# A change to a kernel

A Trainium2 kernel in raw Bass. Each change is traced through the code before it is run; then its result is given, and at the end why.

## The inputs

From the reference program:

~~~python
kernel_name = 'mk_recurrent_d1_jaxref_r8_3ea9d3'
~~~

The reference program's inputs, by name, type and shape:

~~~text
L0_attn_x: float32 [4, 512, 128]
L0_attn_Wq: float32 [8, 128, 128]
L0_attn_Wk: float32 [8, 128, 128]
L0_attn_Wv: float32 [8, 128, 128]
L0_ffn_ln_g: float32 [128]
L0_ffn_ln_b: float32 [128]
L0_ffn_w_qkv: float32 [3072, 128]
L0_ffn_w_lo: float32 [128, 1024]
L0_ffn_rt_q: float32 [2, 128]
L0_ffn_rt_kv: float32 [2, 128]
L0_ffn_qnorm_g: float32 [2, 128]
L0_ffn_cnorm_g: float32 [2, 128]
L0_ffn_null_kv: float32 [2, 2, 16, 1, 64]
L0_ffn_w_q: float32 [2, 1024, 128]
L0_ffn_w_kv: float32 [2, 2048, 128]
L0_ffn_w_out: float32 [2, 128, 1024]
~~~

## The kernel

This version passes the check below. Parts that the changes do not touch are left out, as marked.

~~~python
from contextlib import ExitStack
import numpy as np
import concourse.bass as bass
from concourse import mybir
P = 128
B, N, D = 4, 512, 128
BLK = N // P
NB = B * BLK
HA = 8
DH = 64
H = 16
PAIRS = H // 2
W = 64
NW = N // W
ON_ACT = (3, 4)
WQ = NW - 1
G = 2
NQ, NKV = 32, 128
# ... lines 19 to 25 stand in the diff
TAKEN = -3.0e38
EPS = [max(4.0 * 0.7**i, 0.03) for i in range(NITER + 1)]
LOWEST = -87.33655
SCALE = DH**-0.5
UNITS = 4
# ... lines 31 to 35 left out
def kv_row(w, g, b):
    return (w - KV_W0) * G * B + g * B + b
def q_row(w, g, b):
    return w * G * B + g * B + b
def shape_constants():
    f = np.float32
    c = {}
    c["ident"] = np.eye(P, dtype=f)
    i = np.arange(P)
# ... lines 45 to 47 left out
    cos, sin = np.cos(ang).astype(f), np.sin(ang).astype(f)
    c["cos"] = np.tile(cos.T, (P // (DH // 2), 1))
    c["sin"] = np.tile(sin.T, (P // (DH // 2), 1))
    q, odd = np.arange(P)[:, None] % W, np.arange(P)[:, None] // W == 1
    col = np.arange(BLK * P)[None, :]
    k, i, late = col % W, col // P, col % P // W == 1
    own = late == odd
    see = np.where(own, k <= q, k >= q) & ~(~odd & late & (i == 0))
    c["window"] = np.where(see, 0.0, NEG).astype(f)
    rmask = np.zeros((P, CTX), f)
    rinvk = np.ones((P, 1), f)
    half = np.zeros((P, 3), f)
    for g in range(G):
        for b in range(B):
            for w in range(KV_W0, WQ):
                rmask[kv_row(w, g, b), W * (w + 1):] = NEG
                rinvk[kv_row(w, g, b)] = 1.0 / (NKV * 9.0 / 8.0)
            for w in range(WQ):
                r = Q_AT + q_row(w, g, b)
                rmask[r, W:] = NEG
                rinvk[r] = 1.0 / (NQ * 9.0 / 8.0)
                odd = (w + 1) % 2
                half[r] = [NQ * odd, 1 - odd, odd]
# ... lines 71 to 82 stand in the diff
        def sb(name, shape, dt=F32):
            return ctx.enter_context(nc.sbuf_tensor(name, shape, dt))
        def sem(name):
            return ctx.enter_context(nc.semaphore(name))
        x = sb("x", [P, NB, D])
        xhat = sb("xhat", [P, NB, D])
        G2 = sb("G2", [P, G * H, D])
        W2C = sb("W2C", [P, G * H, D])
        sT = sb("sT", [P, B, N])
        loc = sb("loc", [P, B, N])
        ident = sb("ident", [P, P])
        identb = sb("identb", [P, P], BF16)
        causal = sb("causal", [P, P])
        zerob = sb("zerob", [P, N], BF16)
        cos = sb("cos", [P, N])
        sin = sb("sin", [P, N])
        windowf = sb("windowf", [P, BLK * P])
        windowb = sb("windowb", [P, BLK * P], BF16)
        windowx = sb("windowx", [P, BLK * P], BF16)
        rmask = sb("rmask", [P, CTX])
# ... lines 103 to 109 stand in the diff
        lnb = sb("lnb", [P, 1])
        qg = sb("qg", [P, G])
        nkv = sb("nkv", [P, 2, G, PAIRS])
# ... lines 113 to 120 left out
        RS = sb("RS", [P, CTX])
        RU = sb("RU", [P, CTX])
        RE = sb("RE", [P, CTX])
        rsmax = sb("rsmax", [P, 1])
        rm = sb("rm", [P, 1])
        rna = sb("rna", [P, 1])
        rsum = sb("rsum", [P, 1])
# ... lines 128 to 135 stand in the diff
        rcnt = sb("rcnt", [P, BLK, B])
        EARLY = 14848
        early = sb("early", [P, EARLY])
        STAGE = 13824
        stage = sb("stage", [P, STAGE])
        def part(region, at, shape):
            size = int(np.prod(shape))
            names = "abcdef"[:len(shape)]
            v = region[:, at:at + size]
            if len(shape) == 1:
                return v, at + size
            spec = f"p ({' '.join(names)}) -> p {' '.join(names)}"
            return v.rearrange(spec, **{n: s for n, s in zip(names, shape)}), at + size
        o = 0
        xnT, o = part(early, o, [B, N])
        xlnT, o = part(early, o, [B, N])
# ... lines 152 to 169 left out
        before_routed = o
        nkb, o = part(stage, o, [G, PAIRS, H])
        nvb, o = part(stage, o, [G, PAIRS, H])
        routed_weights = o
# ... lines 174 to 176 left out
        co, o = part(stage, o, [G * PAIRS, D])
        assert o <= STAGE, o
# ... lines 179 to 184 left out
        yT, o = part(stage, o, [2, N])
        vN, o = part(stage, o, [2, BLK, D])
        simA, o = part(stage, o, [2, 3, N])
        assert o <= before_routed, o
        end_of_a = o
        o = 0
        pB, o = part(stage, o, [2, NW, P])
        pTB, o = part(stage, o, [NW, P])
        vS, o = part(stage, o, [2, BLK, P])
        vB, o = part(stage, o, [2, BLK, P])
        assert o <= before_routed, o
# ... lines 196 to 201 stand in the diff
        assert o <= EARLY, o
        nmB = sb("nmB", [P, 2, NW])
        rsB = sb("rsB", [P, 2, NW])
# ... lines 205 to 208 left out
        U, o = part(early, o, [WQ, H, NQ])
        assert o <= dead_in_b - PAIRS * D, o
        OHQ, o = part(early, dead_in_b, [NB, P])
        assert o <= after_b, o
        axC, o = part(early, after_b, [H, WQ, NQ])
        pTC, o = part(early, o, [2, 4 * P])
        assert o <= EARLY, o
        o = 0
        oT, o = part(stage, o, [B, BLK, G, W])
        OHS, o = part(stage, o, [2, BLK, P])
# ... lines 219 to 232 stand in the diff
        pnC = sb("pnC", [P, WQ * 4])
        rsC = sb("rsC", [P, 3, 4])
        riC = sb("riC", [P, WQ * 4])
        pnall = sb("pnall", [P, WQ * 4])
        pn16 = sb("pn16", [P, WQ * 4, 4])
        pnT = sb("pnT", [H, WQ * NQ])
        ps = ctx.enter_context(nc.psum_tensor("ps", [P, 8, N], F32))
# ... lines 240 to 254 left out
        s_xhat = sem("s_xhat")
# ... lines 256 to 260 left out
        w_in = sem("w_in")
# ... lines 262 to 276 left out
        codes = sem("codes")
        qk_out = sem("qk_out")
        roped = sem("roped")
# ... lines 280 to 295 left out
        loc_in = sem("loc_in")
# ... lines 297 to 300 left out
        qsel_in = sem("qsel_in")
        oT_zero = sem("oT_zero")
        u_out = sem("u_out")
        u_act = sem("u_act")
# ... lines 305 to 312 stand in the diff
        csim_out = sem("csim_out")
        cmax_in = sem("cmax_in")
        cexp_in = sem("cexp_in")
# ... lines 316 to 318 left out
        cax_out = sem("cax_out")
# ... lines 320 to 334 left out
        def at_least(eng, s, n):
            if not isinstance(n, int) or n > 0:
                eng.wait_ge(s, n)
# ... lines 338 to 349 left out
        LAST = (G - 1, B - 1, G * B - 1)
# ... lines 351 to 355 left out
        STEP_HEADS = NITER // UNITS
        NU = B * PAIRS
        NG = NU // 2
# ... lines 359 to 361 left out
        W_NULL, W_W2C = 2 * UNITS, 2 * UNITS + 1
        @block.sync
        def _(sp):
            xv = dram["x"].rearrange("b (k p) d -> p (b k) d", p=P)
            for b in range(B):
                sp.dma_start(x[:, b * BLK:(b + 1) * BLK, :], xv[:, b * BLK:(b + 1) * BLK, :]).then_inc(s_x[b], 16)
            sp.dma_start(aq[:], dram["Wq"].rearrange("h e d -> e h d")).then_inc(s_wa, 16)
            sp.dma_start(ak[:], dram["Wk"].rearrange("h e d -> e h d")).then_inc(s_wa, 16)
            sp.dma_start(ident[:], dram["ident"]).then_inc(s_ident, 16)
            sp.dma_start(bv, dram["bv"]).then_inc(s_wb, 16)
            sp.dma_start(bo, dram["bo"]).then_inc(s_wb, 16)
            sp.dma_start(rtq[:], dram["rt_q"]).then_inc(s_const, 16)
            sp.dma_start(rtk[:], dram["rt_kv"]).then_inc(s_const, 16)
            sp.dma_start(lng[:], dram["ln_g"]).then_inc(s_const, 16)
            sp.dma_start(lnb[:], dram["ln_b"]).then_inc(s_const, 16)
# ... lines 377 to 389 stand in the diff
                    for h in range(2):
                        at, to = W * a + DH // 2 * h, DH * h + DH // 2 * f
                        sp.dma_start(qkT[to:to + DH // 2, j % 2, qk, a, :],
                                     rot[at:at + DH // 2, qk, f, :]).then_inc(qk_placed[qk][a], 16)
            for j in range(NG):
                if j >= 2:
                    for h in range(2):
                        sp.wait_ge(sim_out[h], 4 * (j - 1))
# ... lines 398 to 400 left out
            for b in range(B):
                sp.wait_ge(res_in, b + 1)
                sp.dma_start(ov[:, b * BLK:(b + 1) * BLK, :], res[:, b * BLK:(b + 1) * BLK, :]).then_inc(s_out, 16)
            sp.wait_ge(s_out, 16 * B)
        @block.gpsimd
        def _(pool):
# ... lines 407 to 414 left out
            for w in range(KV_W0, WQ):
                for g in range(G):
                    at = kv_row(w, g, 0)
# ... lines 418 to 420 left out
            for w in range(WQ):
                for g in range(G):
                    at = w * B * Q_ROWS + q_row(w, g, 0)
                    last = pool.tensor_copy(flat[:, at:at + (B - 1) * (Q_ROWS + 1) + 1:Q_ROWS + 1],
                                            rtq[:, g:g + 1].broadcast_to([P, B]))
            pool.drain()
            pool.tensor_copy(identb[:], ident[:]).then_inc(s_rt, 1)
            for i, t in enumerate((nkb, nvb)):
                for hf in range(2):
                    rows = slice(hf * DH, (hf + 1) * DH)
                    pool.drain()
                    for g in range(G):
                        flat = t[rows, g].rearrange("p a b -> p (a b)")
                        last = pool.tensor_copy(flat[:, hf::H + 2], nkv[rows, i, g, :])
            last.then_inc(s_null, 1)
            pool.drain()
            pool.memset(zerob[:], 0.0)
            pool.tensor_copy(windowb[:], windowf[:]).then_inc(s_bf, 1)
            pool.wait_ge(prep_in, J_GA + 2)
            def head(h):
                at_least(pool, y_out, 4 * h)
                pool.tensor_copy(gscr[:], GA[:, h, :]).then_inc(g_loaded, 1)
# ... lines 443 to 452 left out
            def add(s):
                k, qk = s % 2, s % 2
                pool.wait_ge(sT_in, 2 if s == 0 else B)
                pool.wait_ge(roped, s + 1)
# ... lines 457 to 459 left out
                for f in range(2):
# ... lines 461 to 464 left out
                    pool.tensor_tensor(to, a, b, (ALU.subtract, ALU.add)[f]).then_inc(rot_in, 1)
# ... lines 466 to 473 left out
            def pick_columns(b):
                if b == 0:
                    pool.wait_ge(qcode_in, 1)
                for j in range(BLK):
                    for g in range(G):
                        r = g * B + b
# ... lines 480 to 485 stand in the diff
            pool.memset(vS[W:P, :, 0, :], 0.0).then_inc(vS_zero, 1)
            pool.drain()
            add(1)
# ... lines 489 to 494 stand in the diff
                if u + 4 < NU:
# ... lines 496 to 519 stand in the diff
                pool.wait_ge(ft_in, 3 * b + 3)
                pool.tensor_tensor(sN[:, b % 2].rearrange("p j n -> p (j n)"),
                                   sN[:, b % 2].rearrange("p j n -> p (j n)"),
                                   yN[:, b % 2].rearrange("p j n -> p (j n)"), ALU.mult).then_inc(sy_ready, 1)
        @block.tensor
        def _(pe):
            def bank(i, n=1):
                return ps[:, i] if n == 1 else ps[:, i:i + n]
            def job(k):
                at_least(pe, prep_in, k - 3)
                return bank(4 + k % 4)
            def product(to, j, lhs, rhs):
                for k in range(4):
                    h = 8 * (j // 2) + 2 * k + j % 2
                    rows = slice(DH * (h % 2), DH * (h % 2 + 1))
                    t = pe.matmul(to[:, k * D:(k + 1) * D], lhs[rows, h // 2, :], rhs[rows, h // 2, :],
# ... lines 536 to 583 left out
            def a_y(h, b, jobs=0):
# ... lines 585 to 587 left out
                if jobs:
                    pe.wait_ge(w_in, min(jobs, W_W2C + W2C_IN_A))
# ... lines 590 to 637 left out
            def score_weights(job, prior):
# ... lines 639 to 642 left out
                for k in range(4):
                    for j, i in ((job, 7), (job + 1, 3)):
                        h = 8 * (j // 2) + 2 * k + j % 2
                        rows = slice(DH * (h % 2), DH * (h % 2 + 1))
# ... lines 647 to 652 left out
            def b_project(s):
                j, qk = divmod(s, 2)
                b, p = divmod(2 * j, PAIRS)
                if s > 0:
                    pe.wait_ge(roped, s)
# ... lines 658 to 662 left out
            def head(h, first, last):
                for b in range(UNITS):
                    nh, nb = (h, b + 1) if b < UNITS - 1 else (h + 1, 0)
                    more = not (last and b == UNITS - 1)
                    at = W_W2C + 2 * b
                    jobs = (at, at + 1) if last and 2 * b < W2C_IN_A else ()
                    ready = (0, 4, 6, 8)[b] if first else 0
                    a_scores(h, b, 0)
                    if b > 0:
                        a_sums(h, b - 1, 2)
                    elif not first:
                        a_sums(h - 1, UNITS - 1, 2)
                    if last and b > 0:
                        close(b - 1)
                    if not more:
                        pe.wait_ge(s_wq, 1)
                        pe.wait_ge(sT_in, 2)
                        b_project(0)
                    if more:
                        a_y(nh, nb, ready if first else at if last and b > 0 else W_NULL + 1)
                    a_scores(h, b, 1)
                    if more and (jobs or first):
                        a_v(nh, nb)
                    if first and b == B - 1:
                        clear_sums(b)
                    a_sums(h, b, 0)
                    if first:
                        if b == 0:
                            score_weights(0, prior=4 * h + b + 2)
                    elif jobs and more:
                        weights(jobs[0], prior=4 * h + b + 2)
                    elif more:
                        a_v(nh, nb)
                    a_scores(h, b, 2)
                    a_sums(h, b, 1)
                    if jobs and more:
                        weights(jobs[1], prior=4 * h + b + 2)
                    if first and b < UNITS - 1:
                        score_weights(2 * b + 2, prior=4 * h + b + 2)
                    if first and b == UNITS - 1:
                        weights(W_NULL, prior=4 * h + b + 2)
            sweep(pe, HA, head)
            b_project(1)
# ... lines 706 to 717 stand in the diff
                pe.transpose(ps[:, 5, 0:Q_ROWS], qhalf[rows, :], ident[rows, rows]).then_inc(code_out, 1)
            def b_values(u):
                b, p = divmod(u, PAIRS)
                if u == 0:
                    pe.wait_ge(sT_in, UNITS - 1)
# ... lines 723 to 728 left out
            def b_scores(u):
                if u > 0:
                    pe.wait_ge(exp_in, 2 * u)
                for h, odd in ((0, 0), (1, 1), (0, 1), (1, 0)):
                    rows = slice(DH * h, DH * (h + 1))
                    pe.matmul(ps[W * odd:W * (odd + 1), 4 + h, :], identb[rows, rows],
                              (windowb if odd == h else windowx)[rows, :], start=True, stop=True)
# ... lines 736 to 740 left out
                for i in range(BLK):
                    for h, odd in ((0, 0), (1, 1), (0, 1), (1, 0)):
                        rows = slice(DH * h, DH * (h + 1))
# ... lines 744 to 753 left out
            def b_turn_probs(u):
                pe.wait_ge(vB_in, min(u + 2, NU))
# ... lines 756 to 762 left out
            def b_mix(u):
# ... lines 764 to 767 left out
                for i in range(BLK):
                    for odd in range(2):
                        w = 2 * i + odd
                        for h in range(2):
                            rows = slice(DH * h, DH * (h + 1))
# ... lines 773 to 776 left out
            def b_out(u):
                b, p = divmod(u, PAIRS)
                if p == 0 and b > 0:
                    pe.wait_ge(loc_in, b)
                pe.wait_ge(ax_in, u + 1)
                pe.matmul(bank(7), bo[:, p, :], axB[:, u % 2, :], start=(p == 0), stop=(p == PAIRS - 1)).then_inc(out_done, 1)
            def pick_queries(b):
                pe.wait_ge(ohq_in, b + 1)
                if b < 2:
                    pe.wait_ge(roped, NU)
                else:
                    pe.wait_ge(qsel_in, b - 1)
# ... lines 789 to 792 left out
            def late_weights(n):
                for j in (n, n + 1):
                    pe.wait_ge(w_in, W_W2C + max(j - 1, W2C_IN_A))
                    product(bank(6 + j % 2), j, cv, co).then_inc(w_out, 1)
            pe.wait_ge(v_in, UNITS * HA)
# ... lines 798 to 806 left out
            pe.wait_ge(w_in, W_W2C + 8)
            pe.wait_ge(vS_zero, 1)
            pe.wait_ge(s_swapped, 2)
            for u in range(NU):
# ... lines 811 to 817 left out
                if u + 1 < NU:
                    b_values(u + 1)
                if u + 4 < NU:
                    b_project(u + 4)
                elif u + 2 >= NU:
                    at = 2 * (u + 2 - NU)
                    pick_queries(at)
# ... lines 825 to 844 stand in the diff
                elif s == 0:
                    at_least(pe, cout_in, it - 1)
                for i in range(2):
                    t = pe.matmul(ps[:, s % 2, i * WQ * NQ:(i + 1) * WQ * NQ], G2[:, g * H + 2 * s + i, :],
                                  qsel[:, g, bass.ds(b, 1), NQ:].rearrange("p o n -> p (o n)"),
                                  start=True, stop=True)
                t.then_inc(u_out, 1)
            def nulls():
                for g in range(G):
                    for b in range(B):
                        for hf in range(2):
                            n = min(P, (WQ - 4 * hf) * NQ)
                            at = (g * B * 2 + b * 2 + hf) * H
                            t = pe.matmul(ps[0:n, 5, at:at + H], qsel[:, g, b, NQ + hf * P:NQ + hf * P + n], NK[:, g, :],
                                          start=True, stop=True)
                t.then_inc(null_out, 1)
            def scores(it, w):
                k, n = max(w - 1, 0), (W if w == 0 else P)
                pe.wait_ge(xt_in, it * 6 + k + 1)
# ... lines 864 to 881 left out
            def mix(it, w):
                n = W if w == 0 else P
                pe.wait_ge(cpT_in, it * WQ + w + 1)
                at_least(pe, cax_in, it * WQ + w)
                pe.matmul(ps[:, 2, :], XN[0:n, max(w - 1, 0), :], pTC[0:n, w % 2, :],
                          start=True, stop=True).then_inc(cax_out, 1)
            def null_probs(it):
                pe.wait_ge(pn16_in, it + 1)
                for w in range(WQ):
                    t = pe.matmul(ps[0:H, 1, 256 + w * NQ:256 + (w + 1) * NQ],
                                  pn16[:, 4 * w:4 * w + 4, :].rearrange("p a b -> p (a b)"), fold[:],
                                  start=True, stop=True)
                t.then_inc(pnT_out, 1)
            def project(g, it, part):
                if part == 0:
                    pe.wait_ge(cax_in, it * WQ + WQ)
                for h in range(part * H // 2, (part + 1) * H // 2):
                    pe.matmul(ps[:, 0, 0:WQ * NQ], W2C[:, g * H + h, :],
                              axC[:, h].rearrange("p w q -> p (w q)"), start=(h == 0), stop=False)
                if part == 1:
                    pe.wait_ge(pnT_in, it + 1)
                    pe.matmul(ps[:, 0, 0:WQ * NQ], NV[:, g, :], pnT[:], start=False, stop=True).then_inc(cout_out, 1)
# ... lines 904 to 910 stand in the diff
                expand(g, b, it, 0)
                expand(g, b, it, 1)
                if before:
# ... lines 914 to 916 left out
                turn(it, 0)
                expand(g, b, it, 2)
                if before:
                    mix(pit, 4)
                expand(g, b, it, 3)
                if before:
                    turn_probs(pit, 6)
                else:
# ... lines 925 to 931 stand in the diff
                turn(it, 1)
                expand(g, b, it, 6)
                expand(g, b, it, 7)
                if before:
# ... lines 936 to 942 stand in the diff
                if before:
                    project(pg, pit, 0)
                else:
                    pe.wait_ge(loc_in, B)
                scores(it, 2)
                if before:
                    null_probs(pit)
                turn_probs(it, 0)
# ... lines 951 to 958 stand in the diff
                    turn_probs(it, w + 1)
                    mix(it, w)
            sequences(pe, sequence)
            def turn_back(b, early=True, late=True):
                at_least(pe, ft_in, 3 * b)
                if early:
                    for j in range(BLK):
                        to = slice(j * P, (j + 1) * P)
                        t = pe.transpose(ps[:, 4, to], OHQ[:, b * BLK + j, :], ident[:])
                    t.then_inc(ft_out, 1)
                    for j in range(BLK):
                        to = slice(j * P, (j + 1) * P)
                        t = pe.transpose(ps[:, 7, to], sT[:, b, to], ident[:])
                    t.then_inc(ft_out, 1)
                if late:
                    for j in range(BLK):
                        to = slice(j * P, (j + 1) * P)
                        t = pe.transpose(ps[:, 6, to], oT[:, b, j].rearrange("p g s -> p (g s)"), ident[:])
# ... lines 977 to 985 left out
            g, _, it = LAST
# ... lines 987 to 1005 left out
        def _(act):
# ... lines 1007 to 1014 left out
            def evacuate(j0, n, to):
                for j in range(n):
                    act.activation(to[:, 4 * j:4 * j + 4, :], job(j0 + j).rearrange("p (a b) -> p a b", b=D),
                                   ACT.Copy).then_inc(prep_in, 1)
            def by_half(to, j):
                at = 8 * (j // 2) + j % 2
# ... lines 1021 to 1028 left out
            for b in range(B):
                act.activation(xnT[:, b, :], job(J_XNT + b), ACT.Copy).then_inc(prep_in, 1)
# ... lines 1031 to 1035 left out
            def descend(i, first=False):
# ... lines 1037 to 1041 left out
                act.activation(rln[:], rsum[:], ACT.Ln, scale=rinvk[:, 0:1]).then_inc(r_l, 1)
            def a_y(h, b):
                act.wait_ge(y_out, 4 * h + b + 1)
                act.activation(yT[:, b % 2, :], ps[:, 7, :], ACT.Copy).then_inc(y_in, 1)
            def a_relu(h, b, s):
                act.wait_ge(sc_out, 3 * (4 * h + b) + s + 1)
                n = (N, 2 * P)[s - 1]
                act.activation(simA[:, b % 2, s, 0:n], ps[:, 4 + s, 0:n], ACT.Relu,
                               scale=1.0 / N).then_inc(relu_in, 1)
            def weights(job, at=7):
# ... lines 1052 to 1061 left out
                t.then_inc(w_in, 1)
            a_y(0, 0)
            def head(h, first=False, last=False, steps=False, jobs=None):
                for b in range(UNITS):
                    if not (last and b == UNITS - 1):
                        a_y(*((h, b + 1) if b < UNITS - 1 else (h + 1, 0)))
                    busy = jobs is not None and not (last and 2 * b >= W2C_IN_A)
                    a_relu(h, b, 1)
                    if first and b == 0:
                        weights(0)
                        weights(1, 3)
                    elif busy and not first:
                        weights(jobs + 2 * b)
                    a_relu(h, b, 2)
                    if steps:
                        descend(4 * h + b, first=(first and b == 0))
                    if first and b < UNITS - 1:
                        weights(2 * b + 2)
                        weights(2 * b + 3, 3)
                    elif busy and not first:
                        weights(jobs + 2 * b + 1)
                if jobs == 0:
                    weights(W_NULL)
# ... lines 1085 to 1090 left out
            def b_exp(u, h):
# ... lines 1092 to 1094 left out
                for i in range(BLK):
                    at = BLK * h + i
# ... lines 1097 to 1099 left out
            def b_probs(u):
                for h in range(2):
                    act.wait_ge(pT_out, 2 * u + h + 1)
                    act.activation(pTB[:, BLK * h:BLK * (h + 1)], ps[:, 2 + h].rearrange("p (i n) -> p i n", n=P),
                                   ACT.Copy).then_inc(pT_in, 1)
            def b_mixed(u):
# ... lines 1106 to 1108 left out
                act.activation(axB[:, u % 2, :], ps[:, 6, :], ACT.Copy).then_inc(ax_in, 1)
            def b_valued(u):
                act.wait_ge(vB_out, u + 1)
                act.activation(vB[:, u % 2], ps[:, 2, :].rearrange("p (k d) -> p k d", d=P), ACT.Copy).then_inc(vB_in, 1)
            def b_local(b):
                act.wait_ge(out_done, PAIRS * (b + 1))
                act.activation(loc[:, b, :], ps[:, 7, :], ACT.Copy).then_inc(loc_in, 1)
            act.preload_act_table_set("exp_and_others")
            b_valued(0)
            for j in range(W2C_IN_A, 8):
                weights(W_W2C + j, 6 + j % 2)
            for u in range(NU):
# ... lines 1121 to 1125 left out
                    b_mixed(u - 1)
                if u + 1 < NU:
                    b_valued(u + 1)
# ... lines 1129 to 1140 stand in the diff
                               ps[:, 0, 0:2 * WQ * NQ].rearrange("p (h w q) -> p h w q", h=2, q=NQ),
                               ACT.Copy, scale=cgs[:, g:g + 1]).then_inc(u_act, 1)
            def probs(it, w):
# ... lines 1144 to 1149 left out
            def probs_turned(it, w):
                n = W if w == 0 else P
                act.wait_ge(cpT_out, it * WQ + w + 1)
                at_least(act, cax_out, it * WQ + w - 1)
                act.activation(pTC[0:n, w % 2, :], ps[0:n, 3, :], ACT.Copy).then_inc(cpT_in, 1)
            def mixed(it, w):
                act.wait_ge(cax_out, it * WQ + w + 1)
                act.activation(axC[:, :, w, :], ps[:, 2, :].rearrange("p (h q) -> p h q", q=NQ),
                               ACT.Copy).then_inc(cax_in, 1)
            def projected(g, b, it):
                act.wait_ge(cout_out, it + 1)
                act.activation(oT[:, bass.ds(b, 1), 0, g, NQ:].rearrange("p o s -> p (o s)"), ps[:, 0, 0:NQ], ACT.Copy)
                act.activation(oT[:, bass.ds(b, 1), 1:, g, :].rearrange("p o j s -> p (o j) s"),
                               ps[:, 0, NQ:WQ * NQ].rearrange("p (j s) -> p j s", s=W),
                               ACT.Copy).then_inc(cout_in, 1)
# ... lines 1165 to 1171 stand in the diff
                turned(it, 0)
                expanded(g, it, 2)
                if before:
                    mixed(before[2], 4)
# ... lines 1176 to 1182 stand in the diff
                expanded(g, it, 6)
                if before:
# ... lines 1185 to 1191 stand in the diff
                probs(it, 2)
                if before:
                    projected(*before)
# ... lines 1195 to 1202 stand in the diff
                        turned(it, w + 3)
                    if w + 1 in ON_ACT:
                        probs_turned(it, w + 1)
                    probs(it, w + 3)
            sequences(act, sequence)
            def turned_back(b, parts=(0, 1, 2)):
                for i in parts:
                    t, k = ((OHS, 4), (sN, 7), (oN, 6))[i]
                    act.wait_ge(ft_out, 3 * b + i + 1)
                    if i == 0:
                        at_least(act, fin_out, b - 1)
                    if i == 1:
                        at_least(act, res_in, b - 1)
                    act.activation(t[:, b % 2], ps[:, k, :].rearrange("p (j n) -> p j n", j=BLK),
                                   ACT.Copy).then_inc(ft_in, 1)
            def exps(b):
                act.wait_ge(y_ready, b + 1)
                at_least(act, res_in, b - 1)
                act.activation(eN[:, b % 2], yN[:, b % 2], ACT.Tanh).then_inc(e_ready, 1)
# ... lines 1222 to 1238 left out
        def _(dve):
# ... lines 1240 to 1257 left out
            dve.tensor_scalar(var3[:, 0, :], mv[:, :, 1], 1e-5, None, ALU.add).then_inc(s_var, 1)
# ... lines 1259 to 1270 left out
            dve.tensor_scalar(var3[:, 2, :], tmp3[:, 0, :], 1e-24 / D, 2.0**40, ALU.max, ALU.mult).then_inc(s_var, 1)
# ... lines 1272 to 1279 left out
            t.then_inc(s_xhat, 1)
# ... lines 1281 to 1283 left out
            qrows = slice(Q_AT, Q_AT + Q_ROWS)
# ... lines 1285 to 1297 left out
            def descend(i):
# ... lines 1299 to 1301 left out
                dve.tensor_scalar(RU[:], RS[:], rna[:, 0:1], rm[:, 0:1], ALU.min, ALU.subtract).then_inc(r_u, 1)
            def pick(rows, n):
                dve.max(rm8[rows, :], RU[rows, 0:n])
                dve.drain()
                dve.match_replace(RU[rows, 0:n], rm8[rows, :], RU[rows, 0:n], TAKEN)
                dve.drain()
# ... lines 1308 to 1310 left out
            def a_diag(h, b):
                dve.wait_ge(sc_out, 3 * (4 * h + b) + 1)
                blocks = lambda t: t.rearrange("p (m n) -> p m n", n=P)
                dve.scalar_tensor_tensor(out=blocks(simA[:, b % 2, 0, :]), in0=blocks(ps[:, 4, :]), scalar=0.0,
                                         in1=causal[:].unsqueeze(1).broadcast_to([P, BLK, P]),
                                         op0=ALU.max, op1=ALU.mult).then_inc(diag_in, 1)
            a_v(0, 0)
            for to in range(2):
                dve.tensor_copy(windowx[W * to:W * (to + 1), :],
                                windowf[W * (1 - to):W * (2 - to), :]).then_inc(s_swapped, 1)
            def exponents():
                new_bound(NITER - 1)
                dve.tensor_scalar(RU[:], RS[:], rna[:, 0:1], 0.0, ALU.subtract, ALU.min)
                dve.drain()
# ... lines 1325 to 1372 stand in the diff
                if s >= 2:
                    dve.wait_ge(rot_in, 2 * (s - 1))
                for to, table in ((rc, cos), (rs, sin)):
                    t = dve.tensor_tensor(to[:, k], ps[:, 0:2], table[:].unsqueeze(1).broadcast_to([P, 2, N]), ALU.mult)
                t.then_inc(roped, 1)
            dve.wait_ge(w_in, W_NULL + 1)
            b_rope(0)
            b_rope(1)
# ... lines 1381 to 1390 stand in the diff
            dve.drain()
            gb = G * B
            dve.tensor_copy(qcode[:, 0, :], qrow_t[:, 0:gb])
            odd_even = qrow_t[:, gb:].rearrange("p (j o r) -> p j o r", o=2, r=gb)
            dve.tensor_tensor(qcode[:, 1:, :], odd_even[:, :, 0, :], odd_even[:, :, 1, :], ALU.add)
# ... lines 1396 to 1398 left out
            dve.tensor_tensor(rcnt[:], rcount[:, :, 0:B], rcount[:, :, B:], ALU.add)
            dve.drain()
            dve.tensor_scalar(rcnt[:], rcnt[:], 1.0, 2.0, ALU.add, ALU.mult)
# ... lines 1402 to 1408 left out
            def b_norm(u, h):
                at = slice(BLK * h, BLK * (h + 1))
# ... lines 1411 to 1413 left out
                dve.tensor_tensor(pB[:, u % 2, at], pB[:, u % 2, at],
                                  riB[:, at].unsqueeze(2).broadcast_to([P, BLK, P]), ALU.mult).then_inc(norm_in, 1)
            dve.wait_ge(pv_done, B)
            def picked(b):
# ... lines 1418 to 1420 left out
                dve.tensor_copy(qsel[:, :, b, :].rearrange("p g (j s) -> p g j s", s=W),
                                ps[:, b % 2, :].rearrange("p (j g s) -> p g j s", g=G, s=W)).then_inc(qsel_in, 1)
            b_rope(3)
            for u in range(NU):
# ... lines 1425 to 1429 left out
                elif u + 2 >= NU:
                    at = 2 * (u + 2 - NU)
# ... lines 1432 to 1434 left out
            def expanded(g, it, s):
                dve.wait_ge(u_out, it * 8 + s + 1)
                dve.tensor_scalar(U[:, :, 2 * s:2 * s + 2, :].rearrange("p w h q -> p h w q"),
                                  ps[:, 1, 0:2 * WQ * NQ].rearrange("p (h w q) -> p h w q", h=2, q=NQ),
                                  cgs[:, g:g + 1], None, ALU.mult).then_inc(u_dve, 1)
            def null_logits():
                dve.wait_ge(null_out, 1)
                for wi in range(4):
                    for h4 in range(4):
                        pick = 1 if wi < WQ - 4 else 2
# ... lines 1445 to 1461 left out
            def norms(it, w):
                n, k = (W if w == 0 else P), w % 3
                dve.wait_ge(cexp_in, it * WQ + w + 1)
                at = slice(4 * w, 4 * w + 4)
# ... lines 1466 to 1469 left out
                dve.tensor_tensor(pC[:, k, :, 0:n], pC[:, k, :, 0:n],
                                  riC[:, at].unsqueeze(2).broadcast_to([P, 4, n]), ALU.mult).then_inc(cnorm_in, 1)
# ... lines 1472 to 1476 left out
            def spread_null(it):
# ... lines 1478 to 1481 left out
                dve.tensor_tensor(pn16[:], pnall[:].unsqueeze(2).broadcast_to([P, WQ * 4, 4]),
                                  own[:, 0:4].unsqueeze(1).broadcast_to([P, WQ * 4, 4]),
                                  ALU.mult).then_inc(pn16_in, 1)
            def null_turned(it):
                dve.wait_ge(pnT_out, it + 1)
                dve.tensor_copy(pnT[:], ps[0:H, 1, 256:256 + WQ * NQ]).then_inc(pnT_in, 1)
# ... lines 1488 to 1520 left out
            def mean(b):
                dve.wait_ge(fin_out, b + 1)
                at_least(dve, sy_ready, b - 1)
                dve.tensor_tensor(yN[:, b % 2], ps[:, 5, :].rearrange("p (j n) -> p j n", j=BLK),
                                  rcnt[:, :, b:b + 1].broadcast_to([P, BLK, D]), ALU.mult).then_inc(y_ready, 1)
            mean(0)
            null_turned(it)
            for b in range(B):
# ... lines 1529 to 1535 left out
                dve.tensor_tensor(res[:, b * BLK:(b + 1) * BLK, :], eN[:, k], x[:, b * BLK:(b + 1) * BLK, :],
                                  ALU.add).then_inc(res_in, 1)
                if b + 2 == B:
                    mean(b + 1)
def kernel(L0_attn_x, L0_attn_Wq, L0_attn_Wk, L0_attn_Wv, L0_ffn_ln_g, L0_ffn_ln_b, L0_ffn_w_qkv, L0_ffn_w_lo,
# ... lines 1541 to 1547 left out
    rows = lambda w: w.reshape(PAIRS, P, D).transpose(1, 0, 2)
# ... lines 1549 to 1571 left out
~~~

## The check

Each version is built for the chip and then run in the instruction-level simulator with its race detector on. The run must end, and the outputs must be finite and agree with the reference within bounds. A version can fail by a data race, a semaphore race, a deadlock, NaN or inf, wrong values, a read of memory that it has not written, or a refusal by the build. The simulator fills memory that was never written with NaN and refuses most reads of bytes that still belong to an earlier tile.

## Change 1, to the kernel above

~~~diff
--- before.py
+++ after.py
@@ -19,7 +19,8 @@
 NITER = 20
 CTX = N - W
 KV_W0 = 2
-KV_ROWS = (WQ - KV_W0) * B * G
+KV_SETS = WQ - KV_W0
+KV_ROWS = KV_SETS * B * G
 Q_ROWS = WQ * B * G
 Q_AT = 64
 NEG = -1.0e30
@@ -71,12 +72,17 @@
     c["rmask"], c["rinvk"], c["half"] = rmask, rinvk, half
     e = np.array(EPS[:NITER], np.float64)
     c["eps"] = np.tile(np.stack([1.0 / e, e]).astype(f)[None], (P, 1, 1))
-    c["iota"] = np.tile(np.arange(1, P + 1, dtype=f), (P, 1))
+    c["iota"] = np.tile(np.arange(1, CTX + 1, dtype=f), (P, 1))
+    c["base"] = np.zeros((P, 1), f)
+    for b in range(B):
+        for g in range(G):
+            for w in range(KV_W0, WQ):
+                c["base"][kv_row(w, g, b)] = b * N - 1
     h4, qq = np.arange(P) // NQ, np.arange(P) % NQ
     c["own"] = (h4[:, None] == np.arange(H)[None, :] % 4).astype(f)
     c["fold"] = (qq[:, None] == np.arange(NQ)[None, :]).astype(f)
     return c
-CONSTS = ["ident", "causal", "cos", "sin", "window", "rmask", "rinvk", "half", "eps", "iota", "own", "fold"]
+CONSTS = ["ident", "causal", "cos", "sin", "window", "rmask", "rinvk", "half", "eps", "iota", "base", "own", "fold"]
 def build(nc, dram, out):
     ctx = ExitStack()
     with ctx:
@@ -103,7 +109,8 @@
         rinvk = sb("rinvk", [P, 1])
         half = sb("half", [P, 3])
         eps = sb("eps", [P, 2, NITER])
-        iota = sb("iota", [P, P])
+        iota = sb("iota", [P, CTX])
+        base = sb("base", [P, 1])
         own = sb("own", [P, H])
         fold = sb("fold", [P, NQ])
         lng = sb("lng", [P, 1])
@@ -128,8 +135,8 @@
         rln = sb("rln", [P, 1])
         rm8 = sb("rm8", [P, 8])
         qhalf = sb("qhalf", [P, P])
-        kvcode = sb("kvcode", [P, 4, KV_ROWS])
-        kvcol = sb("kvcol", [P, 2, 4])
+        chosen = sb("chosen", [P, KV_ROWS], mybir.dt.uint32)
+        xrows = nc.dram_tensor("xrows", (B * N, D), F32, kind="Internal").ap()
         qrow_t = sb("qrow_t", [P, Q_ROWS])
         qcode = sb("qcode", [P, BLK, G * B])
         rcount = sb("rcount", [P, BLK, G * B])
@@ -196,6 +203,7 @@
         o = routed_weights
         rc, o = part(stage, o, [2, 2, N])
         rs, o = part(stage, o, [2, 2, N])
+        end_of_rope = o - B * KV_SETS * D
         axB, o = part(stage, STAGE - 2 * N, [2, N])
         rot, o = part(early, 0, [2, 2, N])
         qkT, o = part(early, after_b, [2, 2, 2, N])
@@ -219,14 +227,14 @@
         oN, o = part(stage, o, [2, BLK, D])
         sN, o = part(stage, o, [2, BLK, D])
         assert o <= routed_weights, o
-        o = routed_weights
+        o = before_routed
+        XT, o = part(stage, o, [2, P])
         XN, o = part(stage, o, [6, D])
-        XT, o = part(stage, o, [2, P])
-        OH, o = part(stage, o, [2, 4, P])
-        yN, o = part(stage, o, [2, BLK, D])
-        eN, o = part(stage, o, [2, BLK, D])
         res, o = part(stage, o, [NB, D])
+        XF, o = part(stage, end_of_rope, [G * B, KV_SETS, D])
+        yN, o = part(stage, end_of_rope + G * B * KV_SETS * D, [2, BLK, D])
         assert o <= STAGE, o
+        eN, _ = part(stage, end_of_rope + (G * B * KV_SETS - 2 * BLK) * D, [2, BLK, D])
         nsC = sb("nsC", [P, G, B, WQ + 1, 4])
         nmC = sb("nmC", [P, 3, 4])
         dnC = sb("dnC", [P, 3, 4])
@@ -305,8 +313,9 @@
         u_dve = sem("u_dve")
         null_out = sem("null_out")
         null_in = sem("null_in")
-        oh_in = sem("oh_in")
-        gx_out = sem("gx_out")
+        s_rows = sem("s_rows")
+        chosen_in = sem("chosen_in")
+        gathered = [sem("gathered_0"), sem("gathered_1")]
         xn_in = sem("xn_in")
         xt_out = sem("xt_out")
         xt_in = sem("xt_in")
@@ -377,13 +386,15 @@
             sp.dma_start(qg[:], dram["qg"]).then_inc(s_const, 16)
             sp.dma_start(cg[:], dram["cg"]).then_inc(s_const, 16)
             sp.dma_start(nkv[:], dram["null"]).then_inc(s_const, 16)
-            tiles = [causal, cos, sin, windowf, rmask, rinvk, half, eps, iota, own, fold]
+            tiles = [causal, cos, sin, windowf, rmask, rinvk, half, eps, iota, base, own, fold]
             for name, t in zip(CONSTS[1:], tiles):
                 sp.dma_start(t[:], dram[name]).then_inc(s_const, 16)
             sp.dma_start(wvT, dram["WvT"]).then_inc(s_wv, 16)
             for t, name in ((cq, "cq"), (ck, "ck"), (cv, "cv"), (co, "co")):
                 sp.dma_start(t, dram[name]).then_inc(s_wc, 16)
             sp.dma_start(wqk_in.rearrange("p a k h f d -> p a (k h f d)"), dram["wqk"]).then_inc(s_wqk, 16)
+            sp.wait_ge(s_xhat, 1)
+            sp.dma_start(xrows.rearrange("(c p) d -> p c d", p=P), xhat[:]).then_inc(s_rows, 16)
             def place(j, qk, a):
                 sp.wait_ge(rot_in, 2 * (2 * j + qk + 1))
                 for f in range(2):
@@ -480,6 +491,10 @@
                         t = pool.tensor_scalar(OHQ[:, b * BLK + j, g * W:(g + 1) * W], iota[:, 0:W],
                                                qcode[:, j, r:r + 1], None, ALU.is_equal)
                 t.then_inc(ohq_in, 1)
+            def gather(g, b, k):
+                at = kv_row(k + 1, g, b)
+                pool.indirect_dma_start(XF[:, (1 - g) * B + b, k - 1, :], None, xrows,
+                                        bass.IndirectOffsetOnAxis(ap=chosen[:, at:at + 1], axis=0)).then_inc(gathered[g], 16)
             add(0)
             pool.drain()
             pool.wait_ge(pv_done, B)
@@ -489,6 +504,8 @@
             shifted(0)
             add(2)
             add(3)
+            pool.wait_ge(s_rows, 16)
+            pool.wait_ge(w_in, W_W2C + 8)
             for u in range(NU):
                 if u + 1 < NU:
                     shifted(u + 1)
@@ -496,24 +513,28 @@
                     add(u + 4)
                 if u < B:
                     pick_columns(u)
-            pool.wait_ge(qsel_in, B)
-            def onehots(g, b, it, k):
-                at_least(pool, gx_out, it * 6 + k - 1)
-                col = (k + 1 - KV_W0) * G * B + g * B
-                pool.tensor_copy(kvcol[:, k % 2, :].unsqueeze(2), kvcode[:, :, bass.ds(b + col, 1)])
-                pool.drain()
-                for c in range((k + 3) // 2):
-                    t = pool.tensor_scalar(OH[:, k % 2, c, :], iota[:], kvcol[:, k % 2, c:c + 1],
-                                           None, ALU.is_equal)
-                t.then_inc(oh_in, 1)
+                if u == 0:
+                    pool.wait_ge(chosen_in, 1)
+                if u < B * KV_SETS:
+                    gather(0, u // KV_SETS, 1 + u % KV_SETS)
+                if u + 4 >= NU:
+                    if u + 4 == NU:
+                        pool.drain()
+                    for k in range(KV_SETS):
+                        gather(1, u + 4 - NU, 1 + k)
+            pool.wait_ge(loc_in, B)
+            pool.memset(oT[:], 0.0).then_inc(oT_zero, 1)
+            def fetch(g, b, it, k):
+                at_least(pool, cax_out, (it - 1) * WQ + k + 2)
+                rows = (xhat[:, bass.ds(b * BLK, 1), :] if k == 0 else
+                        XF[:, bass.ds(b + (1 - g) * B, 1), k - 1, :])
+                pool.tensor_copy(XN[:, k, :], rows.rearrange("p o d -> p (o d)")).then_inc(xn_in, 1)
             def sequence(g, b, it, before):
-                onehots(g, b, it, 1)
-                onehots(g, b, it, 2)
-                for k in range(3, 6):
-                    onehots(g, b, it, k)
-                    if k == 3 and not before:
-                        pool.wait_ge(loc_in, B)
-                        pool.memset(oT[:], 0.0).then_inc(oT_zero, 1)
+                if isinstance(b, int):
+                    pool.wait_ge(gathered[g], 16 * B * KV_SETS)
+                for k in range(KV_SETS + 1):
+                    fetch(g, b, it, k)
+            pool.wait_ge(roped, NU)
             sequences(pool, sequence)
             for b in range(B):
                 pool.wait_ge(y_ready, b + 1)
@@ -706,12 +727,9 @@
             a_sums(HA - 1, UNITS - 1, 2)
             close(UNITS - 1)
             def code_columns():
-                pe.wait_ge(codes, 1)
+                pe.wait_ge(codes, 2)
                 pe.wait_ge(w_in, W_NULL + 1)
-                for c in range(4):
-                    n = min(P, CTX - c * P)
-                    pe.transpose(ps[0:n, 4, c * KV_ROWS:(c + 1) * KV_ROWS], RE[0:KV_ROWS, c * P:c * P + n],
-                                 ident[0:KV_ROWS, 0:KV_ROWS])
+                pe.transpose(ps[:, 4, 0:KV_ROWS], RE[0:KV_ROWS, 0:NKV], ident[0:KV_ROWS, 0:KV_ROWS])
                 rows = slice(Q_AT, Q_AT + Q_ROWS)
                 for g in range(G):
                     pe.transpose(ps[:, 5, W + g * H:W + (g + 1) * H], NKT[:, g, :], ident[0:H, 0:H])
@@ -825,20 +843,10 @@
                     pick_queries(at + 1)
             end = NU - 1
             pe.wait_ge(exp_in, 2 * NU)
-            def gather(b, it, k):
+            def turn(it, k):
                 at_least(pe, xt_in, it * 6 + k)
-                if k > 0:
-                    at_least(pe, oh_in, it * 5 + k)
-                n = 1 if k == 0 else (k + 3) // 2
-                for c in range(n):
-                    onehot = ident[:] if k == 0 else OH[:, k % 2, c, :]
-                    t = pe.matmul(ps[:, 4, 0:D], onehot,
-                                  xhat[:, bass.ds(b * BLK + c, 1), :].rearrange("p o d -> p (o d)"),
-                                  start=(c == 0), stop=(c == n - 1))
-                t.then_inc(gx_out, 1)
-            def turn(it, k):
                 at_least(pe, xn_in, it * 6 + k + 1)
-                pe.transpose(ps[:, 4, P:2 * P], XN[:, k, :], ident[:]).then_inc(xt_out, 1)
+                pe.transpose(ps[:, 4, 0:P], XN[:, k, :], ident[:]).then_inc(xt_out, 1)
             def expand(g, b, it, s):
                 if s > 1:
                     at_least(pe, (u_act, u_dve)[s % 2], it * 4 + s // 2)
@@ -904,7 +912,6 @@
             def sequence(g, b, it, before):
                 if before:
                     pg, _, pit = before
-                gather(b, it, 0)
                 if not before:
                     pe.wait_ge(qsel_in, B)
                     nulls()
@@ -925,7 +932,6 @@
                     b_out(end - 1)
                     b_mix(end)
                 expand(g, b, it, 4)
-                gather(b, it, 1)
                 if before:
                     mix(pit, 5)
                 expand(g, b, it, 5)
@@ -936,7 +942,6 @@
                     mix(pit, 6)
                 else:
                     b_out(end)
-                gather(b, it, 2)
                 scores(it, 0)
                 scores(it, 1)
                 turn(it, 2)
@@ -951,8 +956,6 @@
                 if before:
                     project(pg, pit, 1)
                 for w in range(WQ - 3):
-                    if w + 3 <= 5:
-                        gather(b, it, w + 3)
                     scores(it, w + 3)
                     if w + 3 <= 5:
                         turn(it, w + 3)
@@ -1129,12 +1132,9 @@
                 if u > 1 and u % PAIRS == 1:
                     b_local(u // PAIRS - 1)
             end = NU - 1
-            def gathered(it, k):
-                act.wait_ge(gx_out, it * 6 + k + 1)
-                act.activation(XN[:, k, :], ps[:, 4, 0:D], ACT.Copy).then_inc(xn_in, 1)
             def turned(it, k):
                 act.wait_ge(xt_out, it * 6 + k + 1)
-                act.activation(XT[:, k % 2, :], ps[:, 4, P:2 * P], ACT.Copy).then_inc(xt_in, 1)
+                act.activation(XT[:, k % 2, :], ps[:, 4, 0:P], ACT.Copy).then_inc(xt_in, 1)
             def expanded(g, it, s):
                 act.wait_ge(u_out, it * 8 + s + 1)
                 act.activation(U[:, :, 2 * s:2 * s + 2, :].rearrange("p w h q -> p h w q"),
@@ -1165,7 +1165,6 @@
             def sequence(g, b, it, before):
                 if before:
                     mixed(before[2], 3)
-                gathered(it, 0)
                 expanded(g, it, 0)
                 if not before:
                     b_probs(end)
@@ -1176,7 +1175,6 @@
                 else:
                     b_mixed(end)
                 expanded(g, it, 4)
-                gathered(it, 1)
                 if before:
                     mixed(before[2], 5)
                 turned(it, 1)
@@ -1185,7 +1183,6 @@
                     mixed(before[2], 6)
                 else:
                     b_local(B - 1)
-                gathered(it, 2)
                 probs(it, 0)
                 turned(it, 2)
                 probs(it, 1)
@@ -1195,8 +1192,6 @@
                 else:
                     act.wait_ge(oT_zero, 1)
                 for w in range(WQ - 3):
-                    if w + 3 <= 5:
-                        gathered(it, w + 3)
                     if w > 0:
                         mixed(it, w - 1)
                     if w + 3 <= 5:
@@ -1325,48 +1320,66 @@
                 dve.tensor_scalar(RU[:], RU[:], 1.0 / EPS[NITER], LOWEST, ALU.mult, ALU.max)
                 dve.drain()
             def number():
-                dve.tensor_scalar(RS[:], RU[:], TAKEN / 2, None, ALU.is_lt)
-                dve.drain()
-                dve.memset(RU[:], 1.0)
-                dve.drain()
-                dve.tensor_tensor_scan(RE[:], RU[:], RS[:], 0.0, ALU.mult, ALU.add)
-                dve.drain()
-                dve.scalar_tensor_tensor(out=RE[:], in0=RE[:], scalar=half[:, 0:1], in1=RS[:], op0=ALU.add, op1=ALU.mult)
+                dve.scalar_tensor_tensor(out=RS[kvrows, :], in0=RU[kvrows, :], scalar=TAKEN / 2, in1=iota[kvrows, :],
+                                         op0=ALU.is_lt, op1=ALU.mult)
+                dve.tensor_scalar(RS[qrows, 0:W], RU[qrows, 0:W], TAKEN / 2, None, ALU.is_lt)
+                dve.drain()
+                dve.memset(RU[qrows, 0:W], 1.0)
+                dve.drain()
+                dve.tensor_tensor_scan(RE[qrows, 0:W], RU[qrows, 0:W], RS[qrows, 0:W], 0.0, ALU.mult, ALU.add)
+                dve.drain()
+                dve.scalar_tensor_tensor(out=RE[qrows, 0:W], in0=RE[qrows, 0:W], scalar=half[qrows, 0:1],
+                                         in1=RS[qrows, 0:W], op0=ALU.add, op1=ALU.mult)
                 dve.drain()
                 for i in range(2):
                     t = dve.tensor_scalar(qhalf[qrows, i * W:(i + 1) * W], RE[qrows, 0:W], half[qrows, i + 1:i + 2],
                                           None, ALU.mult)
                 t.then_inc(codes, 1)
+            def position(i):
+                eight = slice(8 * i, 8 * i + 8)
+                dve.max(RE[kvrows, eight], RS[kvrows, :])
+                dve.drain()
+                dve.match_replace(RS[kvrows, :], RE[kvrows, eight], RS[kvrows, :], 0.0)
+                dve.drain()
+            def choose(slot):
+                if slot < NKV // 8:
+                    pick(kvrows, CTX)
+                elif slot == NKV // 8:
+                    number()
+                elif 0 <= slot - FIRST_POSITION < NKV // 8:
+                    position(slot - FIRST_POSITION)
+                elif slot == FIRST_POSITION + NKV // 8:
+                    dve.tensor_scalar(RE[kvrows, 0:NKV], RE[kvrows, 0:NKV], base[kvrows, 0:1], None,
+                                      ALU.add).then_inc(codes, 1)
             def sums(b):
                 dve.wait_ge(pv_done, b + 1)
                 dve.tensor_tensor(sT[:, b, :], ps[:, b, :], xnT[:, b, :], ALU.add).then_inc(sT_in, 1)
-            PICK_UNITS = (HA - 1 - STEP_HEADS) * UNITS
-            assert NKV // 8 == 2 * PICK_UNITS
-            def head(h, first=False, steps=False, picks=False, last=False):
+            kvrows = slice(0, KV_ROWS)
+            FIRST_POSITION = 3 * (NKV // 8 // 3 + 1)
+            def head(h, first=False, steps=False, late=None, last=False):
                 for b in range(UNITS):
                     a_diag(h, b)
-                    if picks:
-                        pick(slice(0, KV_ROWS), CTX)
+                    if late is not None:
+                        choose(3 * (late * UNITS + b))
+                        choose(3 * (late * UNITS + b) + 1)
                     if not (last and b == UNITS - 1):
                         a_v(*((h, b + 1) if b < UNITS - 1 else (h + 1, 0)))
                     if steps and not (first and b == 0):
                         descend(4 * h + b)
-                    if picks:
-                        pick(slice(0, KV_ROWS), CTX)
-                        if b % (UNITS * PICK_UNITS // (NQ // 8) // UNITS) == 0:
+                    if late is not None:
+                        choose(3 * (late * UNITS + b) + 2)
+                        if late == 0:
                             pick(qrows, W)
-                    if last:
-                        if b == 0:
-                            number()
-                        else:
-                            sums(b - 1)
+                    if last and b > 0:
+                        sums(b - 1)
             head(0, first=True, steps=True)
             with dve.Fori(1, STEP_HEADS) as h:
                 head(h, steps=True)
             exponents()
-            with dve.Fori(STEP_HEADS, HA - 1) as h:
-                head(h, picks=True)
-            head(HA - 1, last=True)
+            head(STEP_HEADS, late=0)
+            head(STEP_HEADS + 1, late=1)
+            assert STEP_HEADS + 2 == HA - 1 and NQ // 8 == UNITS
+            head(HA - 1, late=2, last=True)
             def b_rope(s):
                 k = s % 2
                 dve.wait_ge(qk_out, s + 1)
@@ -1381,10 +1394,7 @@
             sums(UNITS - 1)
             b_rope(2)
             dve.wait_ge(code_out, 1)
-            dve.memset(kvcode[:, 3], 0.0)
-            dve.drain()
-            dve.tensor_copy(kvcode[:, 0:3, :], ps[:, 4, 0:3 * KV_ROWS].rearrange("p (c r) -> p c r", c=3))
-            dve.tensor_copy(kvcode[0:W, 3, :], ps[0:W, 4, 3 * KV_ROWS:4 * KV_ROWS])
+            dve.tensor_copy(chosen[:], ps[:, 4, 0:KV_ROWS]).then_inc(chosen_in, 1)
             dve.tensor_copy(qrow_t[:], ps[:, 5, 0:Q_ROWS])
             for g in range(G):
                 dve.tensor_scalar(NK[:, g, :], ps[:, 5, W + g * H:W + (g + 1) * H], qg[:, g:g + 1], None, ALU.mult)
~~~

### Trace

1. The diff in order.
- Constants: `KV_SETS = 5`, `KV_ROWS = 40`; `iota` widens to `[P, CTX]` (448); new const `base`, holding `b*N - 1` on each kv row.
- Buffers: `kvcode`/`kvcol` go; `chosen` (uint32, `[P, 40]`) and DRAM `xrows` arrive.
- Stage layout: `end_of_rope`; `XT`, `XN`, `res` move to `before_routed`; `XF`, `yN`, `eN` are placed from `end_of_rope`; `OH` goes.
- Semaphores: `oh_in`, `gx_out` go; `s_rows`, `chosen_in`, `gathered[2]` arrive.
- SP: after `s_xhat`, one DMA `xhat -> xrows`.
- Pool: `gather`, two waits before the unit loop, gathers in it, `oT` memset moved ahead of `sequences`, `fetch` replaces `onehots`.
- PE: `codes` 2, one transpose into bank 4; matmul `gather` removed; `turn` uses bank 4 columns 0:P.
- ACT: `gathered` removed, `turned` reads columns 0:P.
- DVE: `number`, `position`, `choose`; heads 5 and 6 unrolled; `chosen` copied from bank 4.

2. DVE slots. With `late` 0, 1, 2 the slots run 0..11, 12..23, 24..35. Slots 0..15 pick 16 × 8 = 128 keys; slot 16 is `number()`; 17 is empty; `FIRST_POSITION = 3*(16//3+1) = 18`, so positions fill 18..33, and slot 34 adds `base`. The query picks run in the four trips of `late == 0`, before slot 16. The assert holds: 5 + 2 = 7 = HA - 1 and 32//8 = 4. Nothing is skipped.

3. Are the positions right? `RS` becomes 1..448 where taken and 0 elsewhere. Each `dve.max` yields eight descending values and `match_replace` zeroes them; drains separate the steps. After `base`, the row is `b*512 + pos - 1`, at most 1983 of 2048. The rows of `xrows` are `c*128 + p`, matching `x` loaded as `(k p)` with `c = b*4 + k`. The order of keys within a set changes, but `scores` and `mix` use the same `XN`/`XT` set. The indices are sound.

4. `codes`: `number` increments once and slot 34 once, so `codes >= 2` means both `qhalf` and `RE` are finished. The transpose takes `[40, 128]` to `[128, 40]`, which agrees with `chosen`. Whether the hidden waits on `s_const` follow the extra `base` DMA is not visible; that line is left out.

5. Operands. `scalar_tensor_tensor` takes `RU[kvrows]` and `iota[kvrows]`, both starting at partition 0; the query forms all start at 64. The Trainium skill's VectorE page warns of two SBUF inputs starting in different quadrants, and these do not. The row gather is issued from Pool, where the skill's DMA page puts indirect DMAs.

6. Stage layout. `pB`..`vB` total 2048 + 3·1024 = 5120 and must be ≤ `before_routed`; `oT`, `OHS`, `oN`, `sN` also total 5120, so `XT` at `before_routed` clears them. Relative to `routed_weights` R: `rc`/`rs` occupy R..R+4096; `end_of_rope` is R+1536; `XF` spans R+1536..R+6656. Its first half (g = 1) lies in `rc`/`rs`, its second half (g = 0) past them, where routed weights presumably lie; their exact places are left out. `res` reaches R+2560 and crosses the first half of `XF`, but is written only in the tail. `eN` takes the last eight slots of `XF`, which belong to g = 0.

7. Do gathers land on live bytes? The g = 0 ones follow `pool.wait_ge(w_in, W_W2C + 8)`, by which all W2C jobs are evacuated. The g = 1 ones start at u = 28; the last `add(u + 4)` is `add(31)` at u = 27, and `pool.drain()` stands between. `add(31)` itself waited `roped >= 32`, so DVE has finished writing as well. Counts: g = 0 issues for u = 0..19, 20 × 16 = 320; g = 1 issues 4 × 5 × 16 = 320. The wait is `16 * B * KV_SETS = 320`, the full total, so shared increments cannot satisfy it early.

8. `xrows`: SP waits `s_xhat >= 1` before storing, and Pool waits `s_rows >= 16` before gathering. That pair orders the DRAM write and read.

9. Now the moved memset. Pool's new order after the unit loop is `pool.wait_ge(loc_in, B)`, the `oT` memset, `pool.wait_ge(roped, NU)`, then `sequences(pool, sequence)`, whose `fetch` holds the first `xn_in` increment. In the old code the `loc_in` wait came inside the first sequence, after `onehots` for k = 3, and `xn_in` came from ACT, not Pool. Can `loc_in` reach 4 before any `xn_in`?

10. Producers of `loc_in`: only ACT `b_local`. In the unit loop it fires at `u > 1 and u % PAIRS == 1`: u = 9, 17, 25, giving 3. The fourth is `b_local(B - 1)` in the `else` of ACT's first sequence. That call waits `out_done >= PAIRS * 4 = 32`, and the 32nd increment is `b_out(31)`, printed as `b_out(end)` in the `else` of PE's first sequence.

11. PE's first sequence in program order: `wait_ge(qsel_in, B)`, `nulls()`, `expand` 0 and 1, `turn(it, 0)`, `expand` 2 and 3, later `b_out(end - 1)`, `b_mix(end)`, `expand` 4 and 5, `turn(it, 1)`, then `b_out(end)`. `turn(it, 0)` is unconditional and does `at_least(pe, xn_in, it * 6 + k + 1)`; with it = 0 and k = 0 that is `xn_in >= 1`. The only remaining increment of `xn_in` is in Pool's `fetch`.

12. The ring closes. PE stops at `turn(it, 0)` for `xn_in >= 1`; Pool stops at `loc_in >= 4` before its first `fetch`; `loc_in` 4 needs ACT's `b_local(3)`, which needs `out_done` 32, which needs `b_out(31)`, behind `turn(it, 0)` on PE's in-order stream. ACT also stops early, in `turned(it, 0)` waiting `xt_out >= 1`. Could hidden lines 914 to 916 matter? They precede `turn(it, 0)`, but the printed `b_out(end)`, the 32nd, stands after it. No schedule escapes.

13. Remaining place: `fetch` reuse. `at_least(pool, cax_out, (it - 1) * WQ + k + 2)`: for it = 1, k = 0 it waits 2, meaning w = 0 and 1 are mixed, both readers of `XN[:, 0]`; k = 5 waits 7. These bounds are right. The bank 4 `turn` write waits `xt_in` for the previous k, so that reuse is ordered too.

14. Weighing: indices, gather counts and the overlays that can be traced hold. The unseen `s_const` waits are only a possibility. The cycle of steps 9 to 12 is met on every schedule at the start of the routed phase, before any output is written. The forecast is a deadlock between Pool, PE and ACT.

Verdict before the run: it deadlocks (chance of passing: 3 in 100).

### Result

The version deadlocked.

~~~text
DeadlockException: Deadlock detected!
simulate(): machine quiescent with 42 timeline(s) still parked — deadlock:
  core 0 I-1063: parked on SemWait { wait: SyncWait { sync_type: semaphore, id: 163, ant_name: Some("loc_in"), wait_mode: sem_ge_imm, wait_value: Some(4), wait_reg: None }, receive_overhead_ns: 35 }
  core 0 I-4009: parked on SemWait { wait: SyncWait { sync_type: semaphore, id: 179, ant_name: Some("xn_in"), wait_mode: sem_ge_imm, wait_value: Some(1), wait_reg: None }, receive_overhead_ns: 29 }
  core 0 I-437: parked on SemWait { wait: SyncWait { sync_type: semaphore, id: 201, ant_name: Some("res_in"), wait_mode: sem_ge_imm, wait_value: Some(1), wait_reg: None }, receive_overhead_ns: 0 }
  core 0 I-5895: parked on SemWait { wait: SyncWait { sync_type: semaphore, id: 180, ant_name: Some("xt_out"), wait_mode: sem_ge_imm, wait_value: Some(1), wait_reg: None }, receive_overhead_ns: 8 }
[cut]
~~~

## Trying a fix

Steps 9 to 12 found this ring: Pool's I-1063 parks on loc_in >= 4, PE's I-4009 on xn_in >= 1 and ACT's I-5895 on xt_out >= 1. SP's I-437, at res_in >= 1, merely follows; the list is cut. Fetches 0 and 1 must precede Pool's wait.

~~~diff
--- before.py
+++ after.py
@@ -523,6 +523,4 @@
                     for k in range(KV_SETS):
                         gather(1, u + 4 - NU, 1 + k)
-            pool.wait_ge(loc_in, B)
-            pool.memset(oT[:], 0.0).then_inc(oT_zero, 1)
             def fetch(g, b, it, k):
                 at_least(pool, cax_out, (it - 1) * WQ + k + 2)
@@ -535,4 +533,7 @@
                 for k in range(KV_SETS + 1):
                     fetch(g, b, it, k)
+                    if k == 3 and not before:
+                        pool.wait_ge(loc_in, B)
+                        pool.memset(oT[:], 0.0).then_inc(oT_zero, 1)
             pool.wait_ge(roped, NU)
             sequences(pool, sequence)
~~~

Fetches 0 to 3 have no `cax_out` wait at it = 0, so `turn(it, 0)` and `turn(it, 1)` can proceed, `b_out(end)` follows and `loc_in` reaches 4. The memset still follows `loc_in` and precedes `oT_zero`. `XN` is now written before `loc_in`; `roped`, `w_in` and Pool's drain should cover its former bytes. Layout and counts stay. The main risk is a race or wrong value in the routed phase, which the deadlock kept from running. Chance of passing: 82 in 100.

The patched version passed the check.

The run confirms the cure: the ring is gone and no second fault showed; the patched version was not run on a chip. The rest of the change stays. Pool's fetches 4 and 5 of the first sequence still follow the `loc_in` wait and the memset, though neither fetch needs them; before the change, `onehots` for k = 4 and 5 stood after that wait too. The forecast's cover for `XN`'s former bytes rests partly on left-out lines; the race detector found nothing there.

## Why change 1 failed

The deciding rule comes from the code: each stream meets its waits in program order, so within one stream no wait may stand ahead of an increment that its own count depends on. Before the change, ACT's `gathered(it, 0)` supplied the first `xn_in`, and Pool ran `onehots` for k = 1 to 3 before its wait. A chip would hang too (not run): the Trainium skill's page on hangs names unsatisfiable semaphore waits as a cause.

The trace in hindsight. Steps 9 to 12 decided the case, and they hold.

Step 4 left the `s_const` waits open and step 6 guessed with "presumably" where the routed weights lie; both rest on left-out lines. The patched version moves only the `oT` memset and its wait, so in the simulator neither doubt is a fault. The trace named no second fault, and none showed.

To carry over. When a change makes an engine the new source of a semaphore, or moves one of its waits, look at each wait that now stands ahead of such a source in that engine's stream. Follow the increments that the wait's count needs back through the other engines' program order and check that none of them first needs that source.
